# A change to a kernel

A Trainium2 kernel in raw Bass. Each change is traced through the code before it is run; then its result is given, and at the end why.

## The inputs

From the reference program:

~~~python
kernel_name = 'mk_gnn_preln_d4_gnn_r32_3f9e62'
~~~

The reference program's inputs, by name, type and shape:

~~~text
x: float32 [3125, 64]
src: int32 [53125]
dst: int32 [53125]
edge_attr_32: float32 [53125, 32]
edge_attr_64: float32 [53125, 64]
edge_weight: float32 [53125]
edge_weight_n2: float32 [53125]
L0_gnn_u: float32 [16, 1]
L0_gnn_W1: float32 [97, 128]
L0_gnn_b1: float32 [128]
L0_gnn_W2: float32 [128, 64]
L0_gnn_b2: float32 [64]
L1_gnn_W: float32 [64, 512]
L1_gnn_att_src: float32 [8, 64]
L1_gnn_att_dst: float32 [8, 64]
L1_gnn_bias: float32 [64]
L2_gnn_W1_msg: float32 [192, 64]
L2_gnn_b1_msg: float32 [64]
L2_gnn_W2_msg: float32 [64, 64]
L2_gnn_b2_msg: float32 [64]
L2_gnn_W1_upd: float32 [128, 64]
L2_gnn_b1_upd: float32 [64]
L2_gnn_W2_upd: float32 [64, 64]
L2_gnn_b2_upd: float32 [64]
L3_gnn_W: float32 [64, 64]
L3_gnn_b: float32 [64]
L3_gnn_deg_coeff: float32 [2]
L3_gnn_coeff_param: float32 [3]
L3_gnn_scale_param: float32 [1]
~~~

## The kernel

This version passes the check below. Parts that the changes do not touch are left out, as marked.

~~~python
import concourse.bass as bass
from concourse import mybir
from contextlib import ExitStack
F32 = mybir.dt.float32
BF16 = mybir.dt.bfloat16
I32 = mybir.dt.int32
ALU = mybir.AluOpType
ACT = mybir.ActivationFunctionType
AX = mybir.AxisListType
P = 128
N = 3125
E = 53125
NT = 25
NP = NT * P
M = N + E
J = 440
# ... lines 17 to 19 left out
CP = L // SORT_W
TB = 44
NBLK = J // TB
RING = 2
BIG = 3.4028235e38
KEY_ONE = 1 << 28
D = 64
H = 8
# ... lines 28 to 31 left out
BODIES = 54
# ... lines 33 to 49 left out
LAST = ((0, 24), (24, 12), (36, 8))
GROUPS = [(w, min(4, NT - w)) for w in range(0, NT, 4)]
NG = len(GROUPS)
SIDE = NBLK
# ... lines 54 to 56 left out
class Order:
    def __init__(self, name, sb, dram):
        self.name = name
        self.keep = sb("keep" + name, [P, J])
        self.after = sb("after" + name, [P, J])
# ... lines 62 to 71 left out
def build(nc, a, out):
    top = ExitStack()
# ... lines 74 to 80 stand in the diff
            return nc.dram_tensor(n, s, d, kind="Internal").ap()
        K.ident = sb("ident", [P, P])
        K.x = sb("x", [P, NT, D])
        K.hn = sb("hn", [P, NT, D])
        K.by_src = Order("s", sb, dram)
        K.by_dst = Order("d", sb, dram)
        K.meta = sb("meta", [P, J, 2], I32)
        K.st = sb("st", [P, D])
        K.nodes = sb("nodes", [P, J])
        K.keepc = sb("keepc", [CP, SORT_W])
        K.nxc = sb("nxc", [CP, 1])
        K.nmc = sb("nmc", [CP, 2])
        K.node0c = sb("node0c", [CP, 1], I32)
        K.nodec = sb("nodec", [CP, SORT_W])
        K.base = sb("base", [P, J])
        K.co = sb("co", [P, 5])
        K.co_parts = sb("co_parts", [P, 8])
        K.item_out = sb("item_out", [1, BODIES, IBW], I32)
        K.body_w = sb("body_w", [1, BODIES], I32)
        K.item_slot = sb("item_slot", [1, BODIES, IBW], I32)
        K.item_first = sb("item_first", [1, BODIES], I32)
        K.srct = sb("srct", [P, J], I32)
        K.cid = sb("cid", [P, SORT_W], I32)
        K.pcol = sb("pcol", [P, 1], I32)
        K.iot = sb("iot", [P, NP])
        K.sums0 = dram("sums0", (L, D))
        K.sums2 = dram("sums2", (L, D))
        K.sums3 = dram("sums3", (L, D))
        K.rowsd = dram("rowsd", (P, J, RE), I32)
        K.recp = dram("recp", (L, RE), I32)
        K.pairs = dram("pairs", (SORT_L,), I32)
        K.share = dram("share", (NP,))
        K.tab1 = dram("tab1", (NP, R1))
        K.tab2 = dram("tab2", (2 * NP, R2))
        K.tab3 = dram("tab3", (2 * NP, R3))
        K.g1 = dram("g1", (P, J, D + 1))
        with Phase(K, "ep") as ph:
            K.rows = EdgeRows(ph)
# ... lines 119 to 125 stand in the diff
                with nc.sbuf_tensor("atp", [P, J, 2 * H], F32) as K.atp, Phase(K, "l1g") as rows:
                    K.l1 = SourceRows(rows)
# ... lines 128 to 136 left out
            with nc.sbuf_tensor("wh", [P, NT, R3], F32) as K.wh:
# ... lines 138 to 140 left out
                    layer2_tail(K, T)
                with Phase(K, "l3o") as ph:
# ... lines 143 to 152 stand in the diff
    def __enter__(self):
        return self
    def __exit__(self, kind, *rest):
        if kind is None and self.meet:
# ... lines 157 to 159 left out
            elif self.pool_ahead:
                self.nc.multi_engine_barrier([ET.DVE, ET.Activation, ET.PE, ET.SP])
            else:
                self.nc.all_engine_barrier()
# ... lines 164 to 173 left out
class Phase:
    def __init__(self, K, name):
        self.K, self.nc, self.name, self.st = K, K.nc, name, ExitStack()
# ... lines 177 to 183 left out
    def ps(self, n, s=(P, 512), d=F32):
        return self.st.enter_context(self.nc.psum_tensor(f"{self.name}_{n}", list(s), d))
    def sem(self, n):
# ... lines 187 to 192 stand in the diff
    nc = K.nc
    W = SORT_W
    with Phase(K, "sorts") as ph:
# ... lines 196 to 203 left out
        loaded, step, turned, copied, done_, stored = ph.sems("loaded", "step", "turned", "copied", "done", "stored")
        consts, numbered, framed, cleared, blank, zeroed = ph.sems(
# ... lines 206 to 208 left out
        with Step(nc) as block:
            @block.gpsimd
            def _(pool):
                nc.gpsimd.iota(K.pcol[:, :], [[1, 1]], base=0, channel_multiplier=1).then_inc(consts, 1)
                nc.gpsimd.iota(K.cid[:, :], [[1, W]], base=KEY_ONE, channel_multiplier=W).then_inc(numbered, 1)
# ... lines 214 to 217 left out
                nc.gpsimd.affine_select(out=K.ident[:, :], in_=K.ident[:, :], compare_op=ALU.not_equal, fill=1.0,
                                        base=0, pattern=[[-1, P]], channel_multiplier=1).then_inc(framed, 1)
                nc.gpsimd.memset(K.hn[:, :, :], 0.0).then_inc(blank, 1)
# ... lines 221 to 236 left out
            def _(pe):
                for i in range(AHEAD):
                    edges.project(nc, pe, i)
                pe.wait_ge(framed, 1)
                for m in range(len(turns)):
                    turn_blocks(nc, pe, turns[m], banks, K.ident[:, :], step, turned)
                    for i in units_after(m):
                        edges.project(nc, pe, i)
            @block.scalar
            def _(act):
                for i in range(AHEAD):
                    edges.keep(nc, act, i, K.recp)
                for m in range(len(turns)):
                    keep_partners(nc, act, turns[m], banks, side, turned, copied)
                    for i in units_after(m):
                        edges.keep(nc, act, i, K.recp)
# ... lines 253 to 345 left out
def turn_blocks(nc, pe, turn, banks, ident, step, turned):
    m, c, ready, d = turn
    for h in range(2):
        pe.wait_ge(step, ready[h])
        blocks = halves(c[:, :])[:, :, h]
        for q in range(blocks.shape[1]):
            last = nc.tensor.transpose(banks[h][:, q * P:(q + 1) * P], blocks[:, q], ident)
# ... lines 353 to 359 left out
def sort_destinations(K):
    nc = K.nc
    W = SORT_W
# ... lines 363 to 373 left out
        loaded, step, turned, copied, done_, stored = ph.sems("loaded", "step", "turned", "copied", "done", "stored")
        turns = []
        with Step(nc, pool_ahead=True) as block:
# ... lines 377 to 392 left out
            def _(pe):
                for m in range(len(turns)):
                    turn_blocks(nc, pe, turns[m], banks, K.ident[:, :], step, turned)
            @block.scalar
            def _(act):
                for m in range(len(turns)):
                    keep_partners(nc, act, turns[m], banks, side, turned, copied)
            @block.sync
            def _(sp):
                sp.dma_start(raw[:, :], K.a["nodesd"].rearrange("(p f) -> p f", p=P)).then_inc(loaded, 16)
                sp.dma_start(other[:, 0, :], K.a["srcs"].rearrange("(p f) -> p f", p=P)).then_inc(loaded, 16)
                sp.dma_start(other[:, 1, :], K.a["edge_bits"].rearrange("(p f) -> p f", p=P)).then_inc(loaded, 16)
                sp.wait_ge(done_, 1)
                sp.dma_start(K.pairs.rearrange("(p f) -> p f", p=P), node[:, 0, :]).then_inc(stored, 16)
                sp.dma_start(K.by_dst.key.rearrange("(p f) -> p f", p=P), node[:, 1, :]).then_inc(stored, 16)
                sp.wait_ge(stored, 32)
class EdgeTable:
# ... lines 410 to 416 left out
        self.stored = [ph.sem(f"edges_stored{s}") for s in range(STAGES)]
        self.blank, self.laid, self.listed, self.projected, self.kept = ph.sems(
            "edge_blank", "laid", "listed", "projected", "kept")
# ... lines 420 to 428 left out
        for (b0, b1), landed in zip(LOADS, self.fetched):
            sp.dma_start(self.at[:, b0:b1, :].rearrange("p b c -> p (b c)"), K.a["edges_t"][:, b0 * cols:b1 * cols]).then_inc(landed, 16)
    def project(self, nc, pe, i):
# ... lines 432 to 434 left out
        for (first, _), landed in zip(LOADS, self.fetched):
# ... lines 436 to 439 left out
        for k in range(4):
            c = r * 4 + k
            last = nc.tensor.matmul(self.banks[i % 4][:, k * P:(k + 1) * P], self.at[:, b, c * P:(c + 1) * P], self.W[:, :],
# ... lines 443 to 469 left out
def list_setup(K, by):
    nc = K.nc
    with Phase(K, "set" + by.name) as ph:
# ... lines 473 to 485 left out
        past = ph.sb("past", [P, NP])
# ... lines 487 to 493 left out
        rows = [ph.ps(f"rows{i}", (P, 3 * 512)).rearrange("p (w j) -> p w j", j=512) for i in range(2)]
        after_p = ph.ps("after_p")
        keyed, loaded, hot, fetched, counted, begun, shifted, stored, blank = ph.sems(
            "keyed", "loaded", "hot", "fetched", "counted", "begun", "shifted", "stored", "blank")
# ... lines 498 to 503 left out
        keep, after, node0, fk, nm = by.keep, by.after, by.node0, by.fk, by.nm
        with Step(nc, pool_ahead=True) as block:
# ... lines 506 to 608 left out
            def _(pe):
                for t, (w, n) in enumerate(groups):
# ... lines 611 to 613 left out
                    for i in range(n):
                        last = nc.tensor.matmul(rows[t % 2][:, i, 0:J + 1], held[:, (w + i) * P:(w + i + 1) * P], turned[:, :],
                                                start=True, stop=True)
                    last.then_inc(fetched, 1)
# ... lines 618 to 620 left out
def rounds(engine, body, n=None):
    body(0, True)
    with engine.Fori(1, n or NBLK // RING) as it:
        body(it, False)
class Ring:
# ... lines 626 to 632 stand in the diff
def gather_blocks(nc, pool, ring, table, index, ready, last=None):
    for b in range(NBLK):
        s, it = b % ring.size, b // ring.size
        ready(b, s, it)
        pool.sem_inc(ring.begun, 1)
        for j in range(TB):
            landed = ring.gathered[s]
            if last is not None and b == NBLK - 1:
                landed = [sem for (c, n), sem in zip(LAST, last) if c <= j < c + n][0]
            nc.gpsimd.indirect_dma_start(
                out=ring.rows[:, s, j, :], out_offset=None, in_=table,
                in_offset=bass.IndirectOffsetOnAxis(ap=index(b, s, j), axis=0)
            ).then_inc(landed, 16)
def pieces(ring, last):
    whole = [(b, 0, TB, ring.gathered[b % RING], (b // RING + 1) * TB * 16) for b in range(NBLK - 1)]
    return whole + [(NBLK - 1, c, n, sem, n * 16) for (c, n), sem in zip(LAST, last)]
def seg_masks(v, keep, js, kb, mb=None, nb=None, mk=None):
    v.tensor_copy(kb[:, :], keep[:, js])
    v.drain()
    if nb is not None:
        v.tensor_scalar(nb[:, :], kb[:, :], -1.0, BIG, ALU.add, ALU.mult)
# ... lines 654 to 660 left out
def layer0_pass(K):
    nc = K.nc
    half = D // 2
    with Phase(K, "l0g") as ph:
# ... lines 665 to 670 stand in the diff
            @block.gpsimd
            def _(pool):
                pool.wait_ge(K.by_src.indexed, 1)
                pool.sem_inc(begun, 1)
                for j in range(J):
                    nc.gpsimd.indirect_dma_start(
                        out=rows[:, j, :], out_offset=None, in_=K.a["rec_s"],
                        in_offset=bass.IndirectOffsetOnAxis(ap=K.by_src.ent[:, j:j + 1], axis=0)
                    ).then_inc(gathered[j // TB], 16)
# ... lines 680 to 683 left out
        layer0_sums(K, rows, gathered)
def fill_mask(act, mask, row, F, js):
    return act.copy(mask[:, :, 1:], row[:, js].unsqueeze(1).to_broadcast([P, F, TB]))
# ... lines 687 to 690 left out
def layer0_sums(K, rows, gathered):
    nc = K.nc
    half = D // 2
    with Phase(K, "l0s") as ph:
# ... lines 695 to 699 left out
        blank, filled, scanned, packed = ph.sems("blank", "filled", "scanned", "packed")
        stored = ph.sem("stored")
        out = K.sums0.rearrange("(p j) d -> p j d", p=P)
        with Step(nc, pool_ahead=True) as block:
            @block.sync
            def _(sp):
                for b in range(NBLK):
                    sp.wait_ge(packed, b + 1)
                    sp.dma_start(out[:, b * TB:(b + 1) * TB, :], sums[:, :, :]).then_inc(stored, 16)
                K.edges.wait_stored(sp)
                sp.wait_ge(stored, NBLK * 16)
# ... lines 711 to 761 left out
def collect(K, by, table, nsum, res, pool_ahead=False):
    nc = K.nc
    with Phase(K, "col" + table.tensor.name) as ph:
# ... lines 765 to 772 left out
        tmp = ph.sb("tmp", [P, NT, D + 1])
        nmp = ph.ps("nmp")
# ... lines 775 to 780 stand in the diff
            def _(pool):
                pool.wait_ge(ready, 1)
                pool.sem_inc(begun, 1)
                for w in range(NT):
                    nc.gpsimd.indirect_dma_start(out=res[:, w, :], out_offset=None, in_=table,
                                                 in_offset=bass.IndirectOffsetOnAxis(ap=end[:, w:w + 1], axis=0)).then_inc(got, 16)
            @block.tensor
            def _(pe):
# ... lines 789 to 794 left out
                for w in range(NT):
                    last = nc.tensor.matmul(bp[w // 7][:, w % 7 * (D + 1):(w % 7 + 1) * (D + 1)], sel[:, w * P:(w + 1) * P], car[:, :],
                                            start=True, stop=True)
                last.then_inc(pm, 1)
            @block.vector
            def _(dve):
                v = nc.vector
                v.sem_inc(ready, 1)
# ... lines 803 to 824 left out
                dve.wait_ge(got, NT * 16)
                dve.wait_ge(pm, 3)
                for g in range(4):
                    w0, w1 = 7 * g, min(7 * g + 7, NT)
                    b = bp[g][:, 0:(w1 - w0) * (D + 1)].rearrange("p (w d) -> p w d", d=D + 1)
                    v.tensor_tensor(res[:, w0:w1, 0:nsum], res[:, w0:w1, 0:nsum], b[:, :, 0:nsum], ALU.add)
                    if nsum < D:
                        v.tensor_copy(tmp[:, w0:w1, nsum:], b[:, :, nsum:])
                if nsum < D:
                    v.drain()
                    v.tensor_scalar(has[:, :], tmp[:, :, D], -1.0, BIG, ALU.add, ALU.mult)
                    v.drain()
# ... lines 837 to 843 stand in the diff
    with Phase(K, name) as ph:
        W1 = ph.sb("W1", [F, hid]) if w1 is not None else w1d
        W2 = ph.sb("W2", [hid, D]) if w2 is not None else None
        B1 = ph.sb("B1", [hid, 1]) if w2 is not None else None
        ft = ph.sb("ft", [F, 2, 4 * P])
        ht = ph.sb("ht", [hid, 2, 4 * P])
        pa, pb, pc = ([ph.ps(f"{n}{i}") for i in range(2)] for n in "abc")
        turned, moved, second, used = ph.sems("turned", "moved", "second", "used")
        two = w2 is not None
        if two:
            first, acted = ph.sems("first", "acted")
        if two or w1 is not None:
            loaded = ph.sem("loaded")
        nl = (w1 is not None) + 2 * two
        C = D if two else hid
        with Step(nc, pool_ahead) as block:
            @block.sync
            def _(sp):
                if w1 is not None:
                    sp.dma_start(W1[:, :], w1).then_inc(loaded, 16)
                if two:
                    sp.dma_start(W2[:, :], w2).then_inc(loaded, 16)
                    with nc.allow_non_contiguous_dma(reason="a bias as a column"):
                        sp.dma_start(B1[:, :], b1.unsqueeze(1)).then_inc(loaded, 16)
                if nl:
                    sp.wait_ge(loaded, 16 * nl)
                if send is not None:
# ... lines 871 to 877 stand in the diff
                    if t < n_groups:
                        w, n = groups[t]
                        if t >= 2:
                            pe.wait_ge(moved, t - 1)
                        for k in range(n):
                            last = nc.tensor.transpose(pa[t % 2][0:F, k * P:(k + 1) * P], feat[:, w + k, :], K.ident[:, :])
                        last.then_inc(turned, 1)
                    if t == 1 and nl:
                        pe.wait_ge(loaded, 16 * nl)
                    if 1 <= t <= n_groups:
# ... lines 888 to 890 left out
                        if two:
                            if u >= 2:
                                pe.wait_ge(acted, u - 1)
                            nc.tensor.matmul(pb[u % 2][0:hid, 0:n * P], W1[:, :], ft[:, u % 2, 0:n * P], start=True, stop=True).then_inc(first, 1)
                        else:
                            if u >= 2:
                                pe.wait_ge(used, u - 1)
                            for k in range(n):
                                last = nc.tensor.matmul(pc[u % 2][:, k * C:(k + 1) * C], ft[:, u % 2, k * P:(k + 1) * P], W1[:, :],
                                                        start=True, stop=True)
                            last.then_inc(second, 1)
                    if two and t >= 2:
# ... lines 903 to 906 left out
                        for k in range(groups[u][1]):
                            last = nc.tensor.matmul(pc[u % 2][:, k * C:(k + 1) * C], ht[:, u % 2, k * P:(k + 1) * P], W2[:, :],
# ... lines 909 to 929 left out
            def _(dve):
                for t, (w, n) in enumerate(groups):
                    dve.wait_ge(second, t + 1)
                    put(nc.vector, slice(w, w + n), pc[t % 2][:, 0:n * C].rearrange("p (w c) -> p w c", c=C)).then_inc(used, 1)
def normalise(K, name, pool_ahead=False):
# ... lines 935 to 964 left out
            def _(act):
                act.wait_ge(d1, 1)
                nc.scalar.sqrt(var[:, :], var[:, :]).then_inc(rooted, 1)
def layer0_finish(K):
    nc = K.nc
    with Phase(K, "l0f") as ph:
        res = ph.sb("res", [P, NT, D])
        feat = ph.sb("feat", [P, NT, 97])
# ... lines 973 to 982 left out
            def _(sp):
                sp.dma_start(b2[:, :], K.a["L0_gnn_b2"].unsqueeze(0).to_broadcast([P, D])).then_inc(loaded, 16)
                sp.dma_start(u0[:, :], K.a["L0_gnn_u"][0:1, :].to_broadcast([P, 1])).then_inc(loaded, 16)
# ... lines 986 to 1000 left out
        def put(v, w, ps):
# ... lines 1002 to 1004 left out
    with Phase(K, "t1") as ph:
        W = ph.sb("W", [D, H, D])
        at = ph.sb("at", [D, 2, H, D])
        V = ph.sb("V", [D, 2 * H])
        pr = ph.sb("pr", [D, 2, H, D])
        tab = ph.sb("tab", [P, NT, R1])
        loaded = ph.sem("loaded")
        with Step(nc, True) as block:
            @block.sync
            def _(sp):
                sp.dma_start(W[:, :, :], K.a["L1_gnn_W"].rearrange("k (h c) -> k h c", h=H)).then_inc(loaded, 16)
                for i, n in enumerate(("L1_gnn_att_src", "L1_gnn_att_dst")):
                    sp.dma_start(at[:, i], K.a[n].unsqueeze(0).to_broadcast([D, H, D])).then_inc(loaded, 16)
            @block.vector
            def _(dve):
                v = nc.vector
                v.tensor_copy(tab[:, :, 0:D], K.hn[:, :, :])
                v.memset(tab[:, :, D:D + 1], 1.0)
                v.memset(tab[:, :, D + 17:], 0.0)
                dve.wait_ge(loaded, 48)
                for i in range(2):
                    v.tensor_tensor(pr[:, i], at[:, i], W[:, :, :], ALU.mult)
                v.drain()
                for i in range(2):
# ... lines 1029 to 1044 stand in the diff
    nc.gpsimd.dma_start(K.rowsd[:, cols, :], K.rows.ring.rows[:, s]).then_inc(K.rows.stored[s], 16)
def early_edges(K, first, n):
    nc = K.nc
    ring = K.rows.ring
    with Step(nc, meet=False) as block:
        @block.gpsimd
        def _(pool):
            if first == RING * TB:
# ... lines 1053 to 1058 stand in the diff
                    out=ring.rows[:, s, j, :], out_offset=None, in_=K.recp,
                    in_offset=bass.IndirectOffsetOnAxis(ap=K.by_dst.ent[:, c:c + 1], axis=0)
                ).then_inc(ring.gathered[s], 16)
def remaining_edges(K):
    nc = K.nc
    ring, stored = K.rows.ring, K.rows.stored
    with Step(nc, meet=False) as block:
        @block.gpsimd
        def _(pool):
            def gather(b, it, s, between):
                pool.wait_ge(stored[s], (it - 1) * 16)
                pool.sem_inc(ring.begun, 1)
                for j in range(TB):
                    if j == SETTLE and between is not None:
                        store(*between)
                    nc.gpsimd.indirect_dma_start(
                        out=ring.rows[:, s, j, :], out_offset=None, in_=K.recp,
                        in_offset=bass.IndirectOffsetOnAxis(ap=K.by_dst.ent[:, b * TB + j:b * TB + j + 1], axis=0)
                    ).then_inc(ring.gathered[s], 16)
            def store(it, s):
                store_edges(K, nc, pool, slice((it * RING + s) * TB, (it * RING + s + 1) * TB), s, it * TB * 16)
            for c in range(2 * RING * TB - LEFT, 2 * RING * TB):
# ... lines 1081 to 1083 left out
                ).then_inc(ring.gathered[1], 16)
# ... lines 1085 to 1089 left out
def src_to_tiles(K):
    nc = K.nc
    with Phase(K, "s2t") as ph:
# ... lines 1093 to 1100 left out
        with Step(nc, True) as block:
            @block.sync
            def _(sp):
                sp.dma_start(keyc[:, :], K.pairs[0:L].rearrange("(p j) -> p j", p=CP)).then_inc(loaded, 16)
                with nc.allow_non_contiguous_dma(reason="one value per partition"):
                    sp.dma_start(nxt[:, :], K.pairs[SORT_W:SORT_W + L].rearrange("(p j) -> p j", p=CP)[:, 0:1]).then_inc(loaded, 16)
# ... lines 1107 to 1129 left out
            def _(pe):
                pe.wait_ge(ready, 1)
                for g in range(4):
                    last = nc.tensor.transpose(turn[:, g * P:g * P + CP], srcf[:, g * P:(g + 1) * P], K.ident[0:CP, 0:CP])
                last.then_inc(turned, 1)
class SourceRows:
    def __init__(self, ph):
        self.ring = Ring(ph, R1)
        self.kept = [ph.sem(f"kept{s}") for s in range(RING)]
        self.stored = [ph.sem(f"stored{s}") for s in range(RING)]
def layer1_gather(K):
    nc = K.nc
    ring, kept, stored = K.l1.ring, K.l1.kept, K.l1.stored
# ... lines 1143 to 1148 stand in the diff
                    pool.wait_ge(stored[s], it * 16)
            store_edges(K, nc, pool, slice(RING * TB, (RING + 1) * TB), 0, TB * 16)
            gather_blocks(nc, pool, ring, K.tab1, lambda b, s, j: K.srct[:, b * TB + j:b * TB + j + 1], ready)
        @block.scalar
        def _(act):
            def body(it, first):
                for s in range(RING):
                    act.wait_ge(ring.gathered[s], (it + 1) * TB * 16)
                    act.dma_start(K.g1[:, block_cols(it, s), :], ring.rows[:, s, :, 0:D + 1]).then_inc(stored[s], 16)
                    nc.scalar.copy(K.atp[:, block_cols(it, s), :], ring.rows[:, s, :, D + 1:D + 17]).then_inc(kept[s], 1)
            rounds(act, body)
    layer1_items(K)
def edge_order(K):
    nc = K.nc
    with Phase(K, "eo") as ph:
        key = ph.sb("key", [P, J], I32)
        loaded = ph.sem("loaded")
        with Step(nc, True) as block:
            @block.sync
            def _(sp):
                sp.dma_start(key[:, :], K.by_dst.key[0:L].rearrange("(p j) -> p j", p=P)).then_inc(loaded, 16)
            @block.vector
            def _(dve):
                dve.wait_ge(loaded, 16)
                nc.vector.tensor_scalar(K.by_dst.ent[:, :], key[:, :], 0xFFFF, None, ALU.bitwise_and)
                nc.vector.drain().then_inc(K.rows.ordered, 1)
def layer1_softmax(K):
    nc = K.nc
    W = SORT_W
    with Phase(K, "l1s") as ph:
        A = ph.sb("A", [CP, 2 * H, W])
        F = K.F[0:CP]
        first = ph.sb("first", [P, R1])
# ... lines 1182 to 1186 left out
        last = ph.sb("last", [CP, H])
# ... lines 1188 to 1192 left out
        turned, moved, got, made, crossed, ready, expd, begin, begun = ph.sems(
# ... lines 1194 to 1196 left out
            def _(pool):
                pool.wait_ge(begin, 1)
                pool.sem_inc(begun, 1)
                nc.gpsimd.indirect_dma_start(out=first[0:CP, :], out_offset=None, in_=K.tab1,
                                             in_offset=bass.IndirectOffsetOnAxis(ap=K.node0c[:, 0:1], axis=0)).then_inc(got, 16)
# ... lines 1202 to 1222 left out
            def _(act):
                for r in range(2 * H):
                    act.wait_ge(turned, r + 1)
                    nc.scalar.copy(A[:, r, :], bank[r % 4][0:CP, :]).then_inc(moved, 1)
                for h in range(H):
                    act.wait_ge(ready, h + 1)
                    nc.scalar.activation(F[:, h, :], F[:, h, :], ACT.Exp).then_inc(expd, 1)
                for s in range(RING):
                    act.wait_ge(K.l1.stored[s], NBLK // RING * 16)
# ... lines 1232 to 1296 left out
def layer1_items(K):
    nc = K.nc
    HI = ITEMS // 2
    with Phase(K, "l1i") as ph:
# ... lines 1301 to 1308 left out
        first = ph.sb("first", [1, BODIES])
# ... lines 1310 to 1317 left out
        with Step(nc, act_ahead=True) as block:
            @block.sync
            def _(sp):
                st = K.by_dst.startd.rearrange("(w s) -> w s", s=WIN)
                sp.wait_ge(far, 1)
                with nc.allow_non_contiguous_dma(reason="one value per window"):
                    sp.dma_start(wst[:, 0:1], st[1:1 + P, 0:1]).then_inc(loaded, 16)
                    sp.dma_start(wst[0:NWIN - 1 - P, 1:2], st[1 + P:NWIN, 0:1]).then_inc(loaded, 16)
# ... lines 1326 to 1393 left out
def layer1_spread(K, T):
    nc = K.nc
    HI = ITEMS // 2
    with Phase(K, "l1x") as ph:
        bank = [ph.ps(f"bank{i}") for i in range(4)]
        spread, kept = ph.sems("spread", "kept")
        with Step(nc, True) as block:
            @block.sync
            def _(sp):
                sp.dma_start(T.bias[:, :], K.a["L1_gnn_bias"].unsqueeze(0).to_broadcast([P, D])).then_inc(T.biased, 16)
                sp.dma_start(T.W2[:, :].rearrange("k (i d) -> k i d", i=2),
                             K.a["L2_gnn_W1_msg"][D:3 * D, :].rearrange("(i k) d -> k i d", i=2)).then_inc(T.loaded, 16)
                sp.dma_start(T.b2[:, 0:D], K.a["L2_gnn_b1_msg"].unsqueeze(0).to_broadcast([P, D])).then_inc(T.loaded, 16)
                sp.wait_ge(T.blank, 1)
                for i in range(2):
                    sp.dma_start(T.W[i * D:(i + 1) * D, :, i * D:(i + 1) * D],
                                 K.a["L1_gnn_W"].rearrange("k (h c) -> k h c", h=H)).then_inc(T.loaded, 16)
            @block.vector
            def _(dve):
                v = nc.vector
                v.memset(T.W[:, :, :], 0.0)
                v.memset(T.b2[:, D:], 0.0)
                v.drain().then_inc(T.blank, 1)
                for i in range(4):
                    v.memset(K.acc[:, i * ACC_W // 4:(i + 1) * ACC_W // 4, :], 0.0)
                dve.wait_ge(T.biased, 16)
                v.tensor_tensor(K.x[:, :, :], K.x[:, :, :], T.bias[:, :].unsqueeze(1).to_broadcast([P, NT, D]), ALU.add)
# ... lines 1421 to 1431 left out
            def _(act):
                for n in range(2 * H):
                    h, i = n // 2, n % 2
                    act.wait_ge(spread, n + 1)
                    nc.scalar.copy(K.item_ex[:, h, i * HI:(i + 1) * HI], bank[n % 4][:, 0:HI]).then_inc(kept, 1)
# ... lines 1437 to 1517 left out
PAIRS = [(2 * i, min(2, NT - 2 * i)) for i in range((NT + 1) // 2)]
SETS = ((0, 4), (4, 4), (8, 3), (11, 2))
NS = len(SETS)
TABS = 3
# ... lines 1522 to 1539 left out
        tab = ph.sb("tab", [P, TABS, 4, R2])
# ... lines 1541 to 1543 left out
        scaled, turned, moved, headed, kept, returned = ph.sems("scaled", "turned", "moved", "headed", "kept", "returned")
        added, spread, rooted, normed, turned2, moved2 = ph.sems("added", "spread", "rooted", "normed", "turned2", "moved2")
        second, tabled = ph.sems("second", "tabled")
        stored = [ph.sem(f"stored{i}") for i in range(TABS)]
        last = NT % 2 and len(PAIRS) - 1
        def wide_of(u):
            return D if u == last else P
        K.tab2_stored = [(stored[i], 32 * len(range(i, len(quads), TABS))) for i in range(TABS)]
        with Step(nc, pool_ahead=True) as block:
# ... lines 1553 to 1709 left out
        with Step(nc, meet=False) as block:
            @block.sync
            def _(sp):
                row = lambda n, k: K.a[n].unsqueeze(0).to_broadcast([P, k])
                sp.dma_start(co[:, 0:3], row("L3_gnn_coeff_param", 3)).then_inc(loaded, 16)
                sp.dma_start(co[:, 4:6], row("L3_gnn_deg_coeff", 2)).then_inc(loaded, 16)
                sp.dma_start(co[:, 6:7], row("L3_gnn_scale_param", 1)).then_inc(loaded, 16)
                sp.wait_ge(loaded, 48)
# ... lines 1718 to 1752 left out
            def _(act):
                act.wait_ge(d1, 1)
                nc.scalar.activation(z, z, ACT.Exp).then_inc(a1, 1)
                nc.scalar.activation(K.co[:, 4:5], K.co[:, 4:5], ACT.Exp).then_inc(a1, 1)
                nc.scalar.activation(co[:, 0:3], co[:, 0:3], ACT.Exp).then_inc(a1, 1)
                act.wait_ge(d2, 1)
                nc.scalar.activation(z, z, ACT.Ln).then_inc(a2, 1)
                nc.scalar.activation(K.co[:, 4:5], K.co[:, 4:5], ACT.Ln).then_inc(a2, 1)
# ... lines 1761 to 1768 left out
        self.b1 = ph.sb("b1", [D, 1])
# ... lines 1770 to 1780 left out
        self.stored, self.shared, self.folded = ph.sems("stored", "shared", "folded")
# ... lines 1782 to 1789 left out
        with Step(nc, meet=False) as block:
# ... lines 1791 to 1805 left out
            def _(pe):
                pe.wait_ge(loaded, 144)
                nc.tensor.transpose(turn[0:D, 0:D], W2m[:, :], K.ident[0:D, 0:D]).then_inc(turned, 1)
                pe.wait_ge(laid, 1)
                nc.tensor.matmul(prod[0:D, 0:D], wide[:, :], low[:, :], start=True, stop=True)
                nc.tensor.matmul(prod[0:D + 1, D:2 * D], T.b2w[:, :], low[:, :], start=True, stop=True).then_inc(made, 1)
                pe.wait_ge(T.folded, 1)
# ... lines 1813 to 1833 left out
def layer2_gather(K, T):
    nc = K.nc
    with Phase(K, "l2g") as ph:
# ... lines 1837 to 1839 left out
        ring = Ring(ph, R2)
        held, u = K.rows.ring.gathered, K.rows.ring.rows
# ... lines 1842 to 1846 left out
        shared, turned, moved, projected = ph.sems("shared", "turned", "moved", "projected")
# ... lines 1848 to 1851 left out
        first = ph.sb("first", [P, R2])
        q = ph.sb("q", [P, D])
# ... lines 1854 to 1860 stand in the diff
        parts = pieces(ring, last)
        def cut(t, n):
# ... lines 1863 to 1865 left out
        with Step(nc, pool_ahead=True) as block:
            @block.gpsimd
            def _(pool):
                for sem, count in K.tab2_stored:
                    pool.wait_ge(sem, count)
                nc.gpsimd.indirect_dma_start(out=first[:, :], out_offset=None, in_=K.tab2,
                                             in_offset=bass.IndirectOffsetOnAxis(ap=K.by_dst.node0n[:, 0:1], axis=0)).then_inc(got, 16)
                def ready(b, s, it):
                    if it:
                        pool.wait_ge(fetched[s], it * 16)
                        pool.wait_ge(freed[s], it)
                    else:
                        pool.wait_ge(held[s], ROUNDS * TB * 16)
                gather_blocks(nc, pool, ring, K.tab2, lambda b, s, j: u[:, s, j, D:D + 1], ready, last)
            @block.sync
            def _(sp):
# ... lines 1882 to 1884 left out
                    sp.wait_ge(K.rows.stored[s], (ROUNDS - 1) * 16)
                for i, (b, c0, n, landed, count) in enumerate(parts):
                    s, c = b % RING, b + RING
                    if c < NBLK:
                        sp.wait_ge(freed[s], c // RING)
                        sp.wait_ge(ring.gathered[s], c // RING * TB * 16)
                        sp.dma_start(u[:, s], K.rowsd[:, c * TB:(c + 1) * TB, :]).then_inc(fetched[s], 16)
                    sp.wait_ge(packed, i + 1)
                    sp.dma_start(out[:, b * TB + c0:b * TB + c0 + n, :], sums[:, c0:c0 + n, :]).then_inc(stored, 16)
            @block.tensor
            def _(pe):
                pe.wait_ge(shared, 16)
                for t, (w, n) in enumerate(GROUPS):
                    if t:
                        pe.wait_ge(moved, 2 * t - 1)
                    for k in range(n):
                        lt = nc.tensor.transpose(turn[0:D, k * P:(k + 1) * P], K.hn[:, w + k, :], K.ident[:, :])
# ... lines 1902 to 1906 left out
            def _(act):
                def project(t):
# ... lines 1909 to 1912 left out
                    if t < NG:
# ... lines 1914 to 1916 left out
                def mask(t, row, i, done):
                    b, c0, n, landed, count = parts[i]
# ... lines 1919 to 1922 left out
                def turn_rows(i):
                    b, c0, n, landed, count = parts[i]
# ... lines 1925 to 1953 left out
            def _(dve):
# ... lines 1955 to 1963 left out
                for i, (b, c0, n, landed, count) in enumerate(parts):
                    s = b % RING
                    mix, size = cut(bank_of(i), n), D * (n + 1)
# ... lines 1967 to 1981 left out
                    dve.wait_ge(landed, count)
# ... lines 1983 to 1991 left out
def layer2_tail(K, T):
    nc = K.nc
    by = K.by_dst
    with Phase(K, "l2t") as ph:
# ... lines 1996 to 2008 left out
        mean = ph.sb("mean", [P, NT])
        var = ph.sb("var", [P, NT])
# ... lines 2011 to 2017 stand in the diff
        added, summed, tabled, stored = ph.sems("added", "summed", "tabled", "stored")
        K.tab3_stored = (stored, 2 * NG * 16)
# ... lines 2020 to 2022 left out
        with Step(nc, pool_ahead=True) as block:
            @block.gpsimd
            def _(pool):
                pool.wait_ge(T.stored, T.stores * 16)
                for w in range(NT):
                    nc.gpsimd.indirect_dma_start(out=res[:, w, :], out_offset=None, in_=K.sums2,
                                                 in_offset=bass.IndirectOffsetOnAxis(ap=by.end[:, w:w + 1], axis=0)).then_inc(got[w // 4], 16)
            @block.sync
            def _(sp):
                rows = lambda t: t.rearrange("(w p) r -> p w r", p=P)
                for g, (w, n) in enumerate(GROUPS):
                    sp.wait_ge(tabled, g + 1)
                    sp.dma_start(rows(K.tab3[NP:, :])[:, w:w + n, :], wh[:, w:w + n, :]).then_inc(stored, 16)
                    sp.dma_start(rows(K.tab3[0:NP, 0:C1])[:, w:w + n, :], wh[:, w:w + n, 0:C1]).then_inc(stored, 16)
                sp.wait_ge(*K.tab3_stored)
# ... lines 2038 to 2213 left out
class Layer3Tail:
    def __init__(self, ph):
        self.sums = ph.sb("sums", [P, TB, D])
        self.scale = ph.sb("scale", [P, NT])
        self.stored, = ph.sems("stored")
        self.stores = NBLK - 1 + len(LAST)
def layer3_gather(K, T):
    nc = K.nc
    C1 = D + 1
    with Phase(K, "l3g") as ph:
        ring = Ring(ph, R3)
        keeps = ph.sb("keeps", [P, C1 * FLAT])
        late = [ph.sb(f"late{i}", [P, C1 * (n + 1)]) for i, (c, n) in enumerate(LAST)]
        prod = ph.sb("prod", [P, TB, D])
        sums, stored = T.sums, T.stored
        first = ph.sb("first", [P, R3])
# ... lines 2230 to 2233 left out
        banks = ph.ps("banks", (P, 8 * 512))
        filled, beside = banks[:, 0:C1 * FLAT], banks[:, 6 * 512:]
# ... lines 2236 to 2242 stand in the diff
        def cut(t, f, n):
            return t[:, 0:f * (n + 1)].rearrange("p (f j) -> p f j", f=f)
        def bank_of(i):
            return beside if i == SIDE else filled
        with Step(nc, pool_ahead=True) as block:
            @block.gpsimd
            def _(pool):
                pool.wait_ge(*K.tab3_stored)
                nc.gpsimd.indirect_dma_start(out=first[:, :], out_offset=None, in_=K.tab3,
                                             in_offset=bass.IndirectOffsetOnAxis(ap=K.by_src.node0n[:, 0:1], axis=0)).then_inc(got, 16)
                def ready(b, s, it):
                    if it:
                        pool.wait_ge(freed[s], it)
                gather_blocks(nc, pool, ring, K.tab3, lambda b, s, j: K.by_src.other[:, b * TB + j:b * TB + j + 1], ready, last)
            @block.sync
            def _(sp):
                for i, (b, c0, n, landed, count) in enumerate(parts):
                    sp.wait_ge(packed, i + 1)
                    sp.dma_start(out[:, b * TB + c0:b * TB + c0 + n, :], sums[:, c0:c0 + n, :]).then_inc(stored, 16)
            @block.scalar
            def _(act):
                def mask(t, i, done):
                    b, c0, n, landed, count = parts[i]
# ... lines 2266 to 2268 left out
                def turn_rows(i):
                    b, c0, n, landed, count = parts[i]
                    act.wait_ge(landed, count)
# ... lines 2272 to 2293 left out
            def _(dve):
# ... lines 2295 to 2303 left out
                for i, (b, c0, n, landed, count) in enumerate(parts):
                    s, js = b % RING, slice(b * TB + c0, b * TB + c0 + n)
                    r = ring.rows[:, s, c0:c0 + n]
                    whole, keep = cut(bank_of(i), C1, n), (keeps if i < NBLK - 1 else late[i - NBLK + 1])[:, 0:C1 * (n + 1)]
# ... lines 2308 to 2334 left out
                    v.tensor_tensor(weight[:, 0:n], dot[:, 0:n], K.base[:, js], ALU.mult)
# ... lines 2336 to 2343 left out
def layer3_tail(K, T):
    nc = K.nc
    by = K.by_src
    with Phase(K, "l3t") as ph:
# ... lines 2348 to 2352 left out
        shf = ph.sb("shf", [D, P])
        car = ph.sb("car", [P, D])
# ... lines 2355 to 2361 stand in the diff
            def _(pool):
                pool.wait_ge(T.stored, T.stores * 16)
                for w in range(NT):
                    nc.gpsimd.indirect_dma_start(out=res[:, w, :], out_offset=None, in_=K.sums3,
                                                 in_offset=bass.IndirectOffsetOnAxis(ap=by.end[:, w:w + 1], axis=0)).then_inc(got[w // 4], 16)
# ... lines 2367 to 2380 left out
            def _(dve):
# ... lines 2382 to 2400 left out
                v.tensor_tensor(K.x[:, :, :], K.x[:, :, :], K.wh[:, :, 0:D], ALU.add)
                v.drain()
# ... lines 2403 to 2409 stand in the diff
                    v.tensor_tensor(res[:, ws, :], res[:, ws, :], T.scale[:, ws].unsqueeze(2).to_broadcast([P, n, D]), ALU.mult)
                    v.drain()
                    v.tensor_tensor(K.x[:, ws, :], K.x[:, ws, :], res[:, ws, :], ALU.add).then_inc(done, 1)
            @block.sync
            def _(sp):
                for t, (w, n) in enumerate(GROUPS):
                    sp.wait_ge(done, t + 1)
                    if w + n < NT:
                        sp.dma_start(K.out[w * P:(w + n) * P, :].rearrange("(w p) d -> p w d", p=P), K.x[:, w:w + n, :]).then_inc(stored, 16)
                    else:
                        sp.dma_start(K.out[w * P:N, :], K.x[0:N - w * P, w, :]).then_inc(stored, 16)
                sp.wait_ge(stored, NG * 16)
# ... lines 2422 to 2455 left out
~~~

## The check

Each version is built for the chip and then run in the instruction-level simulator with its race detector on. The run must end, and the outputs must be finite and agree with the reference within bounds. A version can fail by a data race, a semaphore race, a deadlock, NaN or inf, wrong values, a read of memory that it has not written, or a refusal by the build. The simulator fills memory that was never written with NaN and refuses most reads of bytes that still belong to an earlier tile. The race detector takes semaphore waits and drains, with what follows from them, as order. Queue order serves between TensorE's matmuls and transposes, except in the row-tile case below; on another engine it does not order a compute instruction's write after an earlier compute instruction's read, whatever the distance. It also counts as data races, when nothing orders them, two engines on one PSUM bank and 32-partition quadrant, reads included; two matmuls from different row tiles of one tiling mode into one bank and quadrant; and two Pool instructions in which different Q7 cores both read or both write the same 16 partitions, the cores being counted from each operand's start partition. A wait on an engine's compute instruction covers its earlier compute instructions. Most reads of SBUF or PSUM bytes last written under another tensor's name are refused, padding included.

## Change 1, to the kernel above

~~~diff
--- before.py
+++ after.py
@@ -74,7 +74,7 @@
     with top:
         K = Kern()
         K.nc, K.a, K.out = nc, a, out
-        K.semaphores = []
+        K.semaphores, K.gathers = [], []
         def sb(n, s, d=F32):
             return top.enter_context(nc.sbuf_tensor(n, s, d))
         def dram(n, s, d=F32):
@@ -119,7 +119,6 @@
             sort_sources(K)
             layer0_pass(K)
             layer0_finish(K)
-            renew_semaphores(K)
             with nc.sbuf_tensor("F", [P, H, SORT_W], F32) as K.F, \
                     nc.sbuf_tensor("item_rel", [P, ITEMS], F32) as K.item_rel, \
                     nc.sbuf_tensor("sel", [P, 4, ITEMS], F32) as K.sel:
@@ -143,10 +142,19 @@
                     T = Layer3Tail(ph)
                     layer3_gather(K, T)
                     layer3_tail(K, T)
-def renew_semaphores(K):
-    K.nc.clear_and_free_semaphores([s for s in K.semaphores if s not in K.rows.sems])
-    K.nc.all_engine_barrier()
-    K.semaphores = list(K.rows.sems)
+def renew_semaphores(K, sp):
+    kept = {k.num for k in K.rows.sems + K.recent}
+    old = [k for k in K.semaphores if k.num not in kept]
+    nums = sorted(k.num for k in old)
+    first = nums[0]
+    for n, after in zip(nums, nums[1:] + [-1]):
+        if after != n + 1:
+            sp.sem_clear(range(first, n + 1))
+            first = after
+    for k in old:
+        if k not in K.gathers:
+            K.nc.release_semaphore(k)
+    K.semaphores = K.rows.sems + K.recent
 class Step:
     def __init__(self, nc, pool_ahead=False, meet=True, act_ahead=False):
         self.nc, self.pool_ahead, self.meet, self.act_ahead = nc, pool_ahead, meet, act_ahead
@@ -187,6 +195,8 @@
         s = self.nc.alloc_semaphore(name=f"{self.name}_{n}")
         self.K.semaphores.append(s)
         return s
+    def gather_sem(self, n):
+        return self.K.gathers.pop() if self.K.gathers else self.sem(n)
     def sems(self, *names):
         return [self.sem(n) for n in names]
 def sort_sources(K):
@@ -626,7 +636,7 @@
     def __init__(self, ph, width, dt=F32, size=RING, rows=True):
         self.size = size
         self.rows = ph.sb("rows", [P, size, TB, width], dt) if rows else None
-        self.gathered = [ph.sem(f"gathered{s}") for s in range(size)]
+        self.gathered = [ph.gather_sem(f"gathered{s}") for s in range(size)]
         self.begun = ph.sem("begun")
 def block_cols(it, s, size=RING):
     return bass.ds((it * size + s) * TB, TB)
@@ -665,6 +675,7 @@
         rows = ph.sb("rows", [P, J, R0], I32)
         K.bound = ph.sb("bound", [P, J])
         gathered = [ph.sem(f"gathered{b}") for b in range(NBLK)]
+        K.gathers, K.recent = gathered[:NBLK - 1], gathered[NBLK - 1:]
         begun = ph.sem("begun")
         list_setup(K, K.by_src)
         with Step(nc, pool_ahead=True) as block:
@@ -775,6 +786,7 @@
         stp = ph.ps("stp")
         bp = [ph.ps(f"bp{i}") for i in range(4)]
         ready, begun, made, pm, got = ph.sems("ready", "begun", "made", "pm", "got")
+        K.recent = K.recent + [got]
         nm, fk, end = by.nm, by.fk, by.end
         with Step(nc, pool_ahead) as block:
             @block.gpsimd
@@ -837,7 +849,7 @@
                     v.tensor_tensor(tmp[:, :, nsum:D], tmp[:, :, nsum:D], has[:, :].unsqueeze(2).to_broadcast([P, NT, D - nsum]), ALU.add)
                     v.drain()
                     v.tensor_tensor(res[:, :, nsum:], res[:, :, nsum:], tmp[:, :, nsum:D], ALU.max)
-def node_dense(K, name, feat, F, w1, hid, func, b1, w2, put, w1d=None, pool_ahead=False, send=None, stored=None):
+def node_dense(K, name, feat, F, w1, hid, func, b1, w2, put, w1d=None, pool_ahead=False, send=None):
     nc = K.nc
     groups = [(w, min(4, NT - w)) for w in range(0, NT, 4)]
     n_groups = len(groups)
@@ -871,7 +883,6 @@
                     for t, (w, n) in enumerate(groups):
                         sp.wait_ge(used, t + 1)
                         send(sp, slice(w, w + n))
-                    sp.wait_ge(stored, 16 * n_groups)
             @block.tensor
             def _(pe):
                 for t in range(n_groups + 2):
@@ -1029,16 +1040,24 @@
                     v.tensor_reduce(V[:, i * H:(i + 1) * H], pr[:, i], AX.X, ALU.add)
         def put(v, w, ps):
             return v.tensor_copy(tab[:, w, D + 1:D + 17], ps)
-        tab1_stored = ph.sem("tab1_stored")
+        tabled, renewed, past = K.rows.tabled, K.rows.renewed, K.rows.past
         def send(sp, ws):
-            sp.dma_start(K.tab1.rearrange("(w p) r -> p w r", p=P)[:, ws, :], tab[:, ws, :]).then_inc(tab1_stored, 16)
-        node_dense(K, "t1m", K.hn, D, None, 2 * H, None, None, None, put, w1d=V, send=send, stored=tab1_stored)
+            sp.dma_start(K.tab1.rearrange("(w p) r -> p w r", p=P)[:, ws, :], tab[:, ws, :]).then_inc(tabled, 16)
+        node_dense(K, "t1m", K.hn, D, None, 2 * H, None, None, None, put, w1d=V, pool_ahead=True, send=send)
+        with Step(nc, True) as block:
+            @block.sync
+            def _(sp):
+                sp.wait_ge(past, 1)
+                renew_semaphores(K, sp)
+                sp.wait_ge(tabled, 16 * NG)
+                sp.sem_inc(renewed, 1)
 class EdgeRows:
     def __init__(self, ph):
         had = len(ph.K.semaphores)
         self.ring = Ring(ph, RE, I32)
         self.ordered = ph.sem("ordered")
         self.stored = [ph.sem(f"stored{s}") for s in range(RING)]
+        self.past, self.tabled, self.renewed = ph.sems("past", "tabled", "renewed")
         self.sems = ph.K.semaphores[had:]
 def store_edges(K, nc, pool, cols, s, count):
     pool.wait_ge(K.rows.ring.gathered[s], count)
@@ -1053,6 +1072,8 @@
                 pool.wait_ge(K.rows.ordered, 1)
                 K.edges.wait_stored(pool)
                 pool.sem_inc(ring.begun, 1)
+            else:
+                pool.sem_inc(K.rows.past, 1)
             for c in range(first, first + n):
                 s, j = c // TB % RING, c % TB
                 nc.gpsimd.indirect_dma_start(
@@ -1143,6 +1164,7 @@
     with Step(nc, meet=False) as block:
         @block.gpsimd
         def _(pool):
+            pool.wait_ge(K.rows.renewed, 1)
             def ready(b, s, it):
                 if it:
                     pool.wait_ge(kept[s], it)
@@ -1854,7 +1876,7 @@
         blank = ph.sem("blank")
         got, spread, mixed, acted, scanned, packed, kept, trailed = ph.sems(
             "got", "spread", "mixed", "acted", "scanned", "packed", "kept", "trailed")
-        last = ph.sems(*(f"last{i}" for i in range(len(LAST))))
+        last = [ph.gather_sem(f"last{i}") for i in range(len(LAST))]
         stored = T.stored
         fetched, freed = ([ph.sem(f"{n}{s}") for s in range(RING)] for n in ("fetched", "freed"))
         out = K.sums2.rearrange("(p j) d -> p j d", p=P)
@@ -2011,7 +2033,7 @@
         sq = ph.sb("sq", [P, NT, D])
         pa, pb, pc = ([ph.ps(f"{n}{i}") for i in range(2)] for n in "abc")
         pd, pe_ = pa, pb
-        got = [ph.sem(f"got{g}") for g in range(NG)]
+        got = K.collected = [ph.sem(f"got{g}") for g in range(NG)]
         made, crossed, carry, kept, joined = ph.sems("made", "crossed", "carry", "kept", "joined")
         averaged, turned, moved, first, acted, second = ph.sems("averaged", "turned", "moved", "first", "acted", "second")
         spread, rooted, normed, turned3, moved3, third = ph.sems("spread", "rooted", "normed", "turned3", "moved3", "third")
@@ -2236,7 +2258,7 @@
         weight = banks[:, C1 * FLAT:C1 * FLAT + TB]
         blank, got, spread, masked, scanned, packed, cut_masked = ph.sems(
             "blank", "got", "spread", "masked", "scanned", "packed", "cut_masked")
-        last = ph.sems(*(f"last{i}" for i in range(len(LAST))))
+        last = [ph.gather_sem(f"last{i}") for i in range(len(LAST))]
         freed = [ph.sem(f"freed{s}") for s in range(RING)]
         out = K.sums3.rearrange("(p j) d -> p j d", p=P)
         parts = pieces(ring, last)
@@ -2355,7 +2377,7 @@
         res = ph.sb("res", [P, NT, D])
         nmp, stp = ph.ps("nmp"), ph.ps("stp")
         banks = [ph.ps(f"carried{i}") for i in range(4)]
-        got = [ph.sem(f"got{g}") for g in range(NG)]
+        got = K.collected
         made, crossed, carry, done, stored = ph.sems("made", "crossed", "carry", "done", "stored")
         with Step(nc) as block:
             @block.gpsimd
@@ -2403,7 +2425,7 @@
                 for t, (w, n) in enumerate(GROUPS):
                     ws = slice(w, w + n)
                     dve.wait_ge(carry, w // 8 + 1)
-                    dve.wait_ge(got[t], n * 16)
+                    dve.wait_ge(got[t], 2 * n * 16)
                     c = w % 8 * D
                     v.tensor_tensor(res[:, ws, :], res[:, ws, :], banks[w // 8][:, c:c + n * D].rearrange("p (w d) -> p w d", d=D), ALU.add)
                     v.drain()
~~~

### Trace

1. The hunks, in order.
- build: adds `K.gathers`, and drops the `renew_semaphores(K)` call after `layer0_finish`.
- `renew_semaphores(K, sp)`: clears ranges on SP, releases all but `K.gathers`, and has no all-engine barrier.
- `Phase.gather_sem`: pops from `K.gathers`, else allocates. `Ring.gathered` uses it.
- layer0_pass: `K.gathers = gathered[:9]`, `K.recent = gathered[9:]`.
- collect: appends `got` to `K.recent`.
- node_dense: loses `stored` and its final wait.
- t1: sends on `tabled`, runs t1m with `pool_ahead=True`, then a new Step on SP waits `past`, renews, waits `tabled`, increments `renewed`.
- EdgeRows: three new semaphores. early_edges: Pool increments `past` on a call whose `first` is not 88.
- layer1_gather: Pool waits `renewed`.
- l2g and l3g: `last` from the pool of gather semaphores.
- l2t `got` is kept as `K.collected`, and l3t reuses it with a wait of `2 * n * 16`.

2. Range loop. For numbers 5, 6, 9 the pairs are (5,6), (6,9), (9,-1). The first does nothing, the second clears range(5,7) and sets first=9, the third clears range(9,10). Every number is cleared and no kept one lies in a range, since a gap ends it.

3. What is kept. `self.sems = ph.K.semaphores[had:]` is taken after ring.gathered, begun, ordered, stored, past, tabled, renewed were allocated. At that time `K.gathers` is `[]`, because EdgeRows precedes layer0_pass, so its ring semaphores are new and appended. `past`, `tabled` and `renewed` therefore survive the clear. The 9 layer-0 gather semaphores are in `K.semaphores`, are cleared, and are not released.

4. Start values of reused gather semaphores. NBLK = 440/44 = 10. After layer 0 each holds 44·16 = 704. `K.l1 = SourceRows(rows)` comes after `layer0_finish` in build, and the t1 text lies between the layer-0 finish code and `class EdgeRows` with no printed def between, so the renewal is traced first. The l1 ring pops gathered[8] and [7], l2g pops two for its ring and three for `last`, l3g two for its ring: 9 in all. Its three `last` find the list empty and allocate. No semaphore is popped twice, and each starts at 0, so `(it + 1) * TB * 16` and `n * 16` still hold.

5. Does the clear meet an unfinished increment or wait on DVE, ACT, PE or SP? The t1m Step ends in `multi_engine_barrier([ET.DVE, ET.Activation, ET.PE, ET.SP])`, before the SP block. The layer-0 gather completions are waited for by a consumer before that; `dve.wait_ge(got, NT * 16)` does it for collect, whose semaphore is kept in any case. The t1 `loaded` is waited at 48 by DVE. The send DMAs are still in flight, but on `tabled`, which is kept.

6. Does it meet Pool? Pool is no longer in the t1m barrier and waits on old semaphores: `K.edges.wait_stored(pool)`, and `ready` in collect. The wait in the first early_edges precedes the `else` branch that posts `past` on a later call. A wait executed by the sequencer before `pool.sem_inc(K.rows.past, 1)` is ordered before SP's `sp.wait_ge(past, 1)`. Whether collect's Pool block precedes the later early_edges depends on calls left out. The choice to retain `got` in `K.recent` fits that order, and nothing printed contradicts it.

7. Could SP wait on `past` for ever? Pool must reach the second early_edges without something that SP issues after the renewal. early_edges waits for `ordered` and the edge stores, both made earlier. Its Step has `meet=False`. The later call site is also left out; layer1_gather stores columns 88..131 after `renewed` and the wait on `K.rows.ring.gathered[s]` in store_edges, so those gathers are issued earlier on Pool. No cycle is shown.

8. Can Pool use a released number too early? Its next new-number use is in layer1_gather, behind `pool.wait_ge(K.rows.renewed, 1)`. SP increments `renewed` after the clears and after `tabled` reaches 16·7 = 112. The other four engines are held by the new Step's exit barrier (`Step(nc, True)`), which SP enters after the clears. Ordered both ways.

9. Data that the removed all-engine barriers guarded. Pool gathers from `K.tab1`: 7 stores, each adding 16, are complete at 112. The Trainium skill's DMA page says the full increment means that the data has landed. The l1 ring rows may lie over t1, l0f or t1m tensors. DVE, ACT and PE are past the t1m barrier, and the stores that read `tab` are complete at 112, so Pool's DMA writes after `renewed` are clear of them. `K.srct` has no separate wait in layer1_gather in either version; its producer lies before the renewal, and the t1m barrier covers DVE.

10. In the other direction, DVE or ACT may write F, item_rel or atp over bytes that Pool still touches. The consumers' waits of step 5, with the barriers after them, order the gathers that Pool issued before `past`. After it the early gathers write only the ep ring and read `by_dst.ent`, both allocated outside.

11. The `tab` lifetime. node_dense returns with stores in flight, but `tab` belongs to the enclosing t1 phase, and `sp.wait_ge(tabled, 16 * NG)` stands inside it. The t1m scratch (ft, ht, banks) is not a DMA source.

12. `K.collected`. In l2t, `.then_inc(got[w // 4], 16)` runs for w = 0..24: groups 0 to 5 get 64, group 6 gets 16. In l3t the same again gives 128 and 32, matching `2 * n * 16`. Could the second set meet an l2t wait? Pool enters l3g by `pool.wait_ge(*K.tab3_stored)` at 2·7·16 = 224, and every table group depends on its gathered sums. All l2t `got` waits thus precede, and l3t's gathers come later still. Could 128 be met early? All of the first 64 are complete, so only the four new DMAs can bring it. Other l3t waits on `got`, if any, are left out.

13. Semaphore count. Before the renewal there are three new and one fewer, net +2. Afterwards 9 gather and 2 recent ones stay, but 9 pops and 7 collected save 16. The total before the renewal cannot be formed from the printed lines; +2 is small.

14. Other names. `gathered` in layer0_pass still comes from `ph.sem`. list_setup shows no Ring. `last` becomes a list of three, and `zip(LAST, last)` accepts it. `release_semaphore` and a range for `sem_clear` are builder matters; nothing printed refutes them.

15. Weighing. No fault follows from the printed lines. The riskiest new access is the SP clear while Pool runs free. It is closed by `sp.wait_ge(past, 1)` on one side and `pool.wait_ge(K.rows.renewed, 1)` on the other. What remains is the position of the later early_edges call and the builder's treatment of semaphores cleared from SP; a fault there would be a semaphore race. The forecast is a pass.

Verdict before the run: it passes the check (chance of passing: 76 in 100).

### Result

The version deadlocked.

~~~text
DeadlockException: Deadlock detected!
simulate(): machine quiescent with 5 timeline(s) still parked — deadlock:
  The program has branches, so an instruction said to be still to come may never run.
  Core 0: PL is stuck at I-5071 (DMACopy, kernel.py:652): it waits for descriptor-ring space: Sem139 is 704 and must be >= 1408.
  Core 0: ACT is stuck at I-13795 (FusedRegOps, just before kernel.py:1179): l0g_gathered8 (Sem140) is 1104 and must be >= 1408. PL I-5071 (DMACopy, kernel.py:652) would add 16, but PL is stuck at it; 150 more instructions would add to it.
  Core 0: SP is stuck at I-6448 (EventSemaphore, just before kernel.py:1425): barrier_Activation_PE_DVE_SP_release (Sem154) is 0 and must be >= 1. ACT I-6451 (EventSemaphore, just before kernel.py:1458) would add 3, but comes 38 instructions after I-13795, where ACT is stuck; 6 more instructions would add to it.
  Core 0: DVE is stuck at I-6356 (EventSemaphore, just before kernel.py:1269): l1s_moved (Sem213) is 0 and must be >= 16. ACT I-6296 (TensorCopy, kernel.py:1248) would add 1, but comes 10 instructions after I-13795, where ACT is stuck; 15 more instructions would add to it.
  Core 0: PE is stuck at I-6208 (EventSemaphore, just before kernel.py:1232): l1g_kept0 (Sem200) is 1 and must be >= 5. ACT I-6098 (TensorCopy, kernel.py:1180) would add 1, but comes 3 instructions after I-13795, where ACT is stuck.
~~~

## Trying a fix

Pool stops in block 2 of layer1_gather. ACT shows l0g_gathered8 at 1104 = 704 + 25·16, short of the 1408 due after block 2. Pool's descriptor-ring wait wants 1408 from Sem139, likely l0g_gathered7, used for block 1. Since the clear it got 44·16 = 704, so block 1 is complete. The missing 704 is layer 0's share: the ring account still includes it, while `sp.sem_clear` wiped it from the semaphore. The change's clear of the semaphores held in `K.gathers` set this off; SP, DVE and PE wait behind ACT. A repair must keep value and account equal. Leaving these nine uncleared does so without new semaphores; their consumers must then count from 704: layer1_gather's ACT wait, layer2_gather's SP wait and `pieces`, where layer 3's three new `last` semaphores start at 0.

~~~diff
--- before.py
+++ after.py
@@ -144,5 +144,5 @@
                     layer3_tail(K, T)
 def renew_semaphores(K, sp):
-    kept = {k.num for k in K.rows.sems + K.recent}
+    kept = {k.num for k in K.rows.sems + K.recent + K.gathers}
     old = [k for k in K.semaphores if k.num not in kept]
     nums = sorted(k.num for k in old)
@@ -153,7 +153,6 @@
             first = after
     for k in old:
-        if k not in K.gathers:
-            K.nc.release_semaphore(k)
-    K.semaphores = K.rows.sems + K.recent
+        K.nc.release_semaphore(k)
+    K.semaphores = K.rows.sems + K.recent + K.gathers
 class Step:
     def __init__(self, nc, pool_ahead=False, meet=True, act_ahead=False):
@@ -637,4 +636,5 @@
         self.size = size
         self.rows = ph.sb("rows", [P, size, TB, width], dt) if rows else None
+        self.spent = {k.num for k in ph.K.gathers}
         self.gathered = [ph.gather_sem(f"gathered{s}") for s in range(size)]
         self.begun = ph.sem("begun")
@@ -655,6 +655,8 @@
             ).then_inc(landed, 16)
 def pieces(ring, last):
-    whole = [(b, 0, TB, ring.gathered[b % RING], (b // RING + 1) * TB * 16) for b in range(NBLK - 1)]
-    return whole + [(NBLK - 1, c, n, sem, n * 16) for (c, n), sem in zip(LAST, last)]
+    def base(sem):
+        return TB * 16 if sem.num in ring.spent else 0
+    whole = [(b, 0, TB, ring.gathered[b % RING], base(ring.gathered[b % RING]) + (b // RING + 1) * TB * 16) for b in range(NBLK - 1)]
+    return whole + [(NBLK - 1, c, n, sem, base(sem) + n * 16) for (c, n), sem in zip(LAST, last)]
 def seg_masks(v, keep, js, kb, mb=None, nb=None, mk=None):
     v.tensor_copy(kb[:, :], keep[:, js])
@@ -1176,5 +1178,5 @@
             def body(it, first):
                 for s in range(RING):
-                    act.wait_ge(ring.gathered[s], (it + 1) * TB * 16)
+                    act.wait_ge(ring.gathered[s], (it + 2) * TB * 16)
                     act.dma_start(K.g1[:, block_cols(it, s), :], ring.rows[:, s, :, 0:D + 1]).then_inc(stored[s], 16)
                     nc.scalar.copy(K.atp[:, block_cols(it, s), :], ring.rows[:, s, :, D + 1:D + 17]).then_inc(kept[s], 1)
@@ -1910,5 +1912,5 @@
                     if c < NBLK:
                         sp.wait_ge(freed[s], c // RING)
-                        sp.wait_ge(ring.gathered[s], c // RING * TB * 16)
+                        sp.wait_ge(ring.gathered[s], (c // RING + 1) * TB * 16)
                         sp.dma_start(u[:, s], K.rowsd[:, c * TB:(c + 1) * TB, :]).then_inc(fetched[s], 16)
                     sp.wait_ge(packed, i + 1)
~~~

With the nine left at 704, block 1 brings Sem139 to 1408, as the ring wait demands, and every printed consumer counts from the same base. No semaphore is added. Risks are a left-out wait on a reused gather semaphore with the old count, which would pass early, and a released semaphore that a left-out Pool DMA used before the renewal, whose account would be stale in the same way. Both seem less likely than a pass. Chance of passing: 73 in 100.

The patched version passed the check.

The pass bears out that the ring wait and the written waits agree once the nine semaphores keep their 704; no chip ran the patched version. The patch cures the fault and adds no wait. It gives up only clearing those nine; the renewal on SP and their reuse stay. No run tested the two changed `pieces` bases or the SP threshold alone. That no left-out line waits on a reused gather semaphore was a guess, which the pass supports.

## Why change 1 failed

The rule comes from the message and its arithmetic: a descriptor-ring wait counts the increments that Pool's gathers made on a semaphore before an `sp.sem_clear` too, so clearing a semaphore that Pool's gathers have incremented with `sp.sem_clear` alone and then reusing it for Pool's gathers puts its target out of reach. Before the change, `clear_and_free_semaphores` paired each clear with a free, and the later rings allocated afresh. That this call restarts the count is inferred. Whether a chip would hang on the failing version is unclear.

The trace in hindsight. Step 4 is where the fault was missed. From nine semaphores that are "cleared, and are not released" (step 3) it concluded that each "starts at 0, so `(it + 1) * TB * 16` and `n * 16` still hold". That is true of the waits in the code. What was wrong is the unstated assumption that no other wait depends on a Pool DMA's semaphore, and with it the forecast of a pass in step 15.

The contrast was printed: the old code cleared with `clear_and_free_semaphores`, while the new code clears with `sp.sem_clear`, and among the semaphores it clears are nine that later Pool gathers increment. With 440 layer-0 gathers and 440 layer-1 gathers issued by Pool, reclaiming descriptor space was worth a question.

Step 14 put `release_semaphore` aside as a builder matter with "nothing printed refutes them", and step 7 tested only `past` for a deadlock. Step 15 did name "the builder's treatment of semaphores cleared from SP" as open, but expected a semaphore race from it, not a deadlock. The counts in step 12 are right, and so is the 704 in step 4.

To carry over. When a change clears a semaphore that Pool DMAs increment with `sp.sem_clear` alone and reuses it for them, check the descriptor-ring waits as well as the written ones: their target still includes the increments from before the clear. Here leaving the semaphore uncleared and adding its old total to each consumer's threshold passed.
